# A change to a kernel

A Trainium2 kernel in raw Bass. Each change is traced through the code before it is run; then its result is given, and at the end why.

## The inputs

From the reference program:

~~~python
kernel_name = 'mk_gps_d2_gnn_r8_21a7ee'
~~~

The reference program's inputs, by name, type and shape:

~~~text
x: float32 [1250, 512]
src: int32 [20000]
dst: int32 [20000]
edge_attr_8: float32 [20000, 8]
L0_gnn_ln_g: float32 [512]
L0_gnn_ln_b: float32 [512]
L0_gnn_Wq: float32 [512, 512]
L0_gnn_bq: float32 [512]
L0_gnn_Wk: float32 [512, 512]
L0_gnn_bk: float32 [512]
L0_gnn_Wv: float32 [512, 512]
L0_gnn_bv: float32 [512]
L0_gnn_W1: float32 [512, 512]
L0_gnn_b1: float32 [512]
L0_gnn_W2: float32 [512, 512]
L0_gnn_b2: float32 [512]
L0_mix_Wqkv: float32 [1536, 512]
L0_mix_Wout: float32 [512, 512]
L0_mix_bout: float32 [512]
L0_ffn_Wg: float32 [512, 8]
L0_ffn_bg: float32 [8]
L0_ffn_W1: float32 [8, 512, 256]
L0_ffn_b1: float32 [8, 256]
L0_ffn_W2: float32 [8, 256, 512]
L0_ffn_b2: float32 [8, 512]
L1_gnn_W1l: float32 [512, 512]
L1_gnn_b1l: float32 [512]
L1_gnn_W1r: float32 [512, 512]
L1_gnn_W2l: float32 [512, 512]
L1_gnn_b2l: float32 [512]
L1_gnn_W2r: float32 [512, 512]
L1_gnn_ln1_w: float32 [512]
L1_gnn_ln1_b: float32 [512]
L1_gnn_ln2_w: float32 [512]
L1_gnn_ln2_b: float32 [512]
L1_mix_Wq: float32 [512, 512]
L1_mix_Wk: float32 [512, 512]
L1_mix_Wv: float32 [512, 512]
L1_mix_Wo: float32 [512, 512]
L1_mix_bo: float32 [512]
L1_mix_proj: float32 [266, 64]
L1_ffn_Wg: float32 [512, 16]
L1_ffn_bg: float32 [16]
L1_ffn_We: float32 [16, 512, 512]
L1_ffn_be: float32 [16, 512]
~~~

## The kernel

This version passes the check below. Parts that the changes do not touch are left out, as marked.

~~~python
from collections import namedtuple
from contextlib import ExitStack
import concourse.bass as bass
from concourse import mybir
import numpy as np
P = 128
N = 1250
D = 512
E = 20000
H = 8
HD = D // H
NT = 10
NP = NT * P
LAST = N - (NT - 1) * P
KC = D // P
GRP = [(0, 4), (4, 4), (8, 2)]
CH = [(0, 512), (512, 512), (1024, 256)]
EP = 125
# ... lines 19 to 25 left out
M = 266
MC = [(0, 128), (128, 128), (256, 10)]
# ... lines 28 to 62 left out
    return c, np.broadcast_to(np.arange(NP, dtype=np.float16), (P, NP)).copy()
class Build:
# ... lines 65 to 67 left out
    def over(self, name, new, shape, dt=F32, words=0):
        return self.nc.alloc_sbuf_tensor_at(f"s{self.stage}_{new}", shape, dt, offset=self.where[name] + 4 * words)
# ... lines 70 to 72 left out
        def sb(name, shape, dt=F32):
            self.where[name] = -(-nc.sbuf_base // 32) * 32
            return ctx.enter_context(nc.sbuf_tensor(f"s{n}_{name}", shape, dt))
# ... lines 76 to 84 left out
    def semaphore(self, name):
# ... lines 86 to 89 left out
    def link(ins):
        n[0] += 1
        ins.then_inc(sem, 1)
        eng.wait_ge(sem, n[0])
# ... lines 94 to 97 left out
    def take(self):
        n, k = self.n, len(self.banks)
        self.n += 1
        if n >= k:
            self.pe.wait_ge(self.free, n - k + 1)
        return self.banks[n % k]
    def done(self, ins):
        ins.then_inc(self.full, 1)
# ... lines 106 to 108 left out
    def take(self):
        self.n += 1
        self.eng.wait_ge(self.full, self.n)
        return self.banks[(self.n - 1) % len(self.banks)]
    def done(self, ins):
        ins.then_inc(self.free, 1)
    def all_done(self):
        self.eng.wait_ge(self.free, self.n)
def product(nc, dst, lhs, rhs, first=True, last=True):
# ... lines 118 to 124 left out
def chunks(w, c0=0, cw=D):
    return [w[:, c, c0:c0 + cw] for c in range(w.shape[1])]
def transposes(nc, fill, rows, ident, t0, nt, c):
    dst = fill.take()
    for t in range(nt):
        last = nc.tensor.transpose(dst[:, t * P:(t + 1) * P], rows[:, t0 + t, c * P:(c + 1) * P], ident)
    fill.done(last)
class Norm:
# ... lines 133 to 135 left out
    def stats(self, link, rows, stats_sem):
# ... lines 137 to 153 left out
    def apply(self, out, rows, t):
        return self.nc.scalar.activation(out[:, t, :], rows[:, t, :], ACT.Identity, scale=self.ln[:, 1, t:t + 1],
                                         bias=self.ln[:, 2, t:t + 1])
class RowNorm:
# ... lines 158 to 160 left out
    def stats(self, dve, link, rows, n):
# ... lines 162 to 176 left out
        return self.nc.scalar.activation(out, rows, ACT.Identity, scale=self.ln[:, n % 4, 2:3], bias=self.ln[:, n % 4, 3:4])
# ... lines 178 to 181 left out
def prepare(b, top):
    nc, a = b.nc, b.a
    psb, _, _ = b.tools(top, "")
    b.cst = psb("cst", [P, 1056 + BITS])
# ... lines 186 to 188 left out
    b.cols = psb("cols", [P, 28])
# ... lines 190 to 198 left out
    cst = b.cst
    ident = cst[:, 0:128]
    b.sort = top.enter_context(ExitStack())
    psb, _, so = b.tools(b.sort, "scattered")
# ... lines 203 to 208 left out
    with ExitStack() as ctx:
        sb, ps, s = b.tools(ctx, "cst_in iota_in x_in ids_in ew_in gb_in zeroed stats roots root2 scaled xn tp tp_free onehot "
                                "chain_v counted offs_ps based pairs mm mm_free ids rec_ready pad_ready zero_in "
                                "pad_out kv_sb consts lnb")
# ... lines 213 to 228 left out
        bias = sb("bias", [P, 2, D])
# ... lines 230 to 233 left out
        before = sb("before", [EP, EP], BF16)
# ... lines 235 to 240 left out
        bank = [ps(f"bank{i}", [P, D]) for i in range(8)]
# ... lines 242 to 298 left out
        def _(act):
            n = [0]
            def take():
                n[0] += 1
                act.wait_ge(s.tp, n[0])
                return bank[(n[0] - 1) % 4]
# ... lines 305 to 319 left out
            for t in range(NT):
                nc.scalar.activation(xn[:, t, :], b.R0[:, t, :], ACT.Identity, scale=ln[:, 1, t:t + 1],
                                     bias=ln[:, 2, t:t + 1]).then_inc(s.xn, 1)
            act.wait_ge(s.gb_in, 16)
            for t0, nt in GRP:
                for c in range(KC):
                    src = take()
                    cols = slice(t0 * P, (t0 + nt) * P)
# ... lines 328 to 444 left out
            def take():
                n[0] += 1
                if n[0] > 4:
                    pe.wait_ge(s.tp_free, n[0] - 4)
                return bank[(n[0] - 1) % 4]
# ... lines 450 to 508 left out
def linear_attention(b, top):
    nc, a, cst = b.nc, b.a, b.cst
    ident = cst[:, 0:128]
    with ExitStack() as ctx:
        sb, ps, s = b.tools(ctx, "fa fa_free fd fd_free kmax kexp qsub qexp qn v_in krow qT_in ctx_in cv ca "
                                "dst_oh dst_ps dst_sb deg_out deg_in degmax q_in")
# ... lines 515 to 527 left out
        cx = sb("cx", [P, KC, P])
# ... lines 529 to 541 left out
        bank = [ps(f"bank{i}", [P, D]) for i in range(8)]
# ... lines 543 to 636 left out
        def _(act):
# ... lines 638 to 649 left out
            for m in range(KC):
                act.wait_ge(s.kmax, m + 1)
                nc.scalar.activation(kT[:, m, 0:N], kT[:, m, 0:N], ACT.Exp, bias=nmax[:, m:m + 1],
                                     accum_out=ksum[:, m:m + 1]).then_inc(s.kexp, 1)
# ... lines 654 to 736 left out
def edge_scores(b, top):
    nc, a = b.nc, b.a
    psb, _, _ = b.tools(top, "")
# ... lines 740 to 742 left out
    b.den = psb("den", [P, NT, 3 * H])
    b.fold = top.enter_context(ExitStack())
    psb, _, _ = b.tools(b.fold, "")
# ... lines 746 to 748 left out
    psb, _, _ = b.tools(b.mid, "")
# ... lines 750 to 754 left out
    with ExitStack() as ctx:
        sb, ps, s = b.tools(ctx, "loaded loaded1 qh ql identb zeroed ids idsT dist away ohT qe prod red wv_in vs vs_free v_sb")
# ... lines 757 to 774 left out
        recs, W, cst = b.recs, b.W, b.cst
# ... lines 776 to 903 left out
def edge_softmax(b, top):
    nc, cst = b.nc, b.cst
    G = ST // 16
    with ExitStack() as ctx:
        sb, ps, s = b.tools(ctx, "c srep_s tpw tps evac ends sel selc carried squared minus back spread tb fin less fw fw_free row1")
# ... lines 909 to 913 left out
        T = sb("T", [P, G, P])
        M = [sb(f"M{q}", [P, G, P]) for q in range(2)]
# ... lines 916 to 924 left out
        bank = [ps(f"sb{i}", [P, D]) for i in range(8)]
        W, recs = b.W, b.recs
        ident = cst[:, 0:128]
# ... lines 928 to 936 left out
        def _(dve):
# ... lines 938 to 984 left out
            def subtract(n):
# ... lines 986 to 1064 left out
def edge_sums(b, top):
    nc = b.nc
    with ExitStack() as ctx:
        sb, ps, s = b.tools(ctx, "zeroed made0 made1 oh0 oh1 used ready kept counts rounded stored split cv")
# ... lines 1069 to 1125 left out
        def _(pe):
            for t, g in groups_of(b, pe):
# ... lines 1128 to 1133 left out
                den = acc[:, bass.ds(g & 1, 1), 2, 256:256 + 3 * H].rearrange("p s w -> p (s w)") if t else acc[:, 0, 2, 256:256 + 3 * H]
# ... lines 1135 to 1178 left out
def attention_out(b, top):
    nc, a, cst = b.nc, b.a, b.cst
    ident = cst[:, 0:128]
    b.route = top.enter_context(ExitStack())
    psb, _, _ = b.tools(b.route, "")
# ... lines 1184 to 1189 left out
    with ExitStack() as ctx:
        sb, ps, s = b.tools(ctx, "fa fa_free fd fd_free fv fv_half fv_free lg lg_free pf pf_free b_in listed routed g_in normed biased stats sd scaled xf cv cp "
                                "consts expd shifted sums hot inv rows stored kept w12h w12l woh wol wo_used mixh mixl vTl")
# ... lines 1193 to 1198 left out
        sb("gap", [P, 112])
# ... lines 1200 to 1203 left out
        bias = b.over("wr_in", "bias", [P, 2, D])
        mixh, mixl = b.over("wr_in", "mixh", [P, KC, P], F32R, D), b.over("xnT", "mixl", [P, KC, NP], F32R)
        rden = b.over("wr_in", "rden", [P, NT, H], F32, 2 * D)
# ... lines 1207 to 1209 left out
        ix8, two, mp = sb("ix8", [P, 8], U32), b.over("wr_in", "two", [P, NT, 2, EXP0], F32, 2 * D + 160), sb("mp", [P, 2, EXP0])
# ... lines 1211 to 1215 left out
        ends = sb("ends", [P, 2])
# ... lines 1217 to 1229 left out
        bank = [ps(f"bank{i}", [P, D]) for i in range(8)]
        _, _, z = b.tools(ctx, "xt xts hid hb gel ht hts sec ysb wl_in")
# ... lines 1232 to 1234 left out
        over = lambda name, shape, words: b.over("xnT", name, shape, F32, words)
# ... lines 1236 to 1249 left out
        def _(sp):
            sp.dma_start(bias[:, 0, :], bcast(a["L0_gnn_b2"])).then_inc(s.b_in, 16)
            sp.dma_start(bias[:, 1, :], bcast(a["L0_mix_bout"])).then_inc(s.b_in, 16)
            for c in range(KC):
                sp.dma_start(wo[:, c, :], a["L0_mix_WoutT"][c * P:(c + 1) * P, :]).then_inc(wo_in[c], 16)
            sp.dma_start(wg[:, :, :], row_chunks(a["L0_ffn_Wg"])).then_inc(s.g_in, 16)
            sp.dma_start(bg[:, :], bcast(a["L0_ffn_bg"])).then_inc(s.g_in, 16)
# ... lines 1257 to 1260 left out
            for t in range(NT):
# ... lines 1262 to 1265 left out
                sp.wait_ge(s.xf, t + 1)
# ... lines 1267 to 1279 left out
        def _(pool):
# ... lines 1281 to 1284 left out
            def mixed(t):
# ... lines 1286 to 1290 left out
                nc.gpsimd.tensor_tensor(mixl[:, :, t * P:(t + 1) * P], x, mixh[:, :, :], ALU.subtract).then_inc(s.mixl, 1)
            def biased(t):
                nc.gpsimd.tensor_tensor(R0[:, t, :], R0[:, t, :], bias[:, 0, :], ALU.add).then_inc(s.biased, 1)
# ... lines 1294 to 1307 left out
        def _(dve):
# ... lines 1309 to 1311 left out
            def weigh(t):
                v.tensor_tensor(vals[:, t, :].rearrange("p (h d) -> p h d", h=H), vals[:, t, :].rearrange("p (h d) -> p h d", h=H),
                                rden[:, t, :].unsqueeze(2).broadcast_to([P, H, HD]), ALU.mult).then_inc(s.normed, 1)
# ... lines 1315 to 1320 left out
            for c in range(KC):
                dve.wait_ge(s.w12h, c + 1)
                v.tensor_tensor(w12l[:, c, :], b.w12[:, c, :], w12h[:, c, :], ALU.subtract).then_inc(s.w12l, 1)
# ... lines 1324 to 1338 left out
            for c in range(KC):
                dve.wait_ge(s.woh, c + 1)
                v.tensor_tensor(wol[:, c, :], wo[:, c, :], woh[:, c, :], ALU.subtract).then_inc(s.wol, 1)
# ... lines 1342 to 1347 left out
            def choose(t):
                dve.wait_ge(s.lg, t + 1)
                if t == 0:
                    dve.wait_ge(s.g_in, 32)
# ... lines 1352 to 1358 left out
                if t == NT - 1:
                    link(v.tensor_tensor(late[:, :], two[:, t, 0, :], two[:, t, 1, :], ALU.add))
                    v.tensor_scalar(both[:, t, :], late[:, :], ends[:, 0:1], None, ALU.mult).then_inc(s.sums, 1)
                else:
                    v.tensor_tensor(both[:, t, :], two[:, t, 0, :], two[:, t, 1, :], ALU.add).then_inc(s.sums, 1)
# ... lines 1364 to 1447 left out
            v.tensor_tensor(lgs[:, :, :], lgs[:, :, :], top8[:, :, 0:1].broadcast_to([P, NT, EXP0]), ALU.subtract).then_inc(s.shifted, 1)
# ... lines 1449 to 1479 left out
        def _(act):
# ... lines 1481 to 1494 left out
            for t in range(NT + 1):
                if t:
                    norm.apply(act, vals[:, t - 1, :], R0[:, t - 1, :], t - 1).then_inc(s.xf, 1)
# ... lines 1498 to 1504 left out
            nc.scalar.activation(lgs[:, :, :], lgs[:, :, :], ACT.Exp).then_inc(s.expd, 1)
            nc.scalar.activation(b.best[:, :, :], b.best[:, :, :], ACT.Exp).then_inc(s.expd, 1)
# ... lines 1507 to 1532 left out
        def _(pe):
# ... lines 1534 to 1546 left out
            def counts(t):
                pe.wait_ge(s.sums, t + 1)
# ... lines 1549 to 1553 left out
            for t in range(2):
                pe.wait_ge(s.normed, t + 1)
# ... lines 1556 to 1558 left out
            pe.wait_ge(s.g_in, 32)
            for t in range(NT + 2):
# ... lines 1561 to 1566 left out
                if t < NT:
                    dst = fd.take()
                    pe.wait_ge(s.mixl, t + 1)
                    xh, xl = chunks(mixh, 0, P), tile(mixl, t)
                    product(nc, dst[:, :], xh + xl + xh, chunks(woh) * 2 + chunks(wol), last=False).then_inc(s.wo_used, 1)
                    pe.wait_ge(s.fv_free, t + 1)
                    xh, xl = chunks(vTh[t % 2], 0, P), chunks(vTl[t % 2], 0, P)
                    fd.done(product(nc, dst[:, :], xh + xl + xh, chunks(w12h) * 2 + chunks(w12l), first=False))
                if t + 2 < NT:
                    pe.wait_ge(s.normed, t + 3)
                    turn(fv, t + 2)
                if 1 <= t <= NT:
                    pe.wait_ge(s.xf, t)
# ... lines 1580 to 1645 left out
def sage(b, top):
    nc, a, cst = b.nc, b.a, b.cst
    ident = cst[:, 0:128]
    with ExitStack() as ctx:
        sb, ps, s = b.tools(ctx, "fa fa_free fy fy_half fy_free fd fd_free stats sd scaled xn z_in hn hw hb h1 cv  "
                                "mid at_in w_in b_in lnv_in x3a wv_in wk_in whi wll wrl xf xlo x_out xh xl wvh wvl wkh wkl fv fv_free b2_in c24 cbt cbs b_hi b_st bb bbs acc")
# ... lines 1652 to 1656 left out
        xhi = [sb(f"xhi{i}", [P, KC, P], F32R) for i in range(2)]
        xlo = [b.over("xnT", f"xlo{i}", [P, KC, P], F32R, (8 + i) * D) for i in range(2)]
# ... lines 1659 to 1666 left out
        bank = [ps(f"bank{i}", [P, D]) for i in range(8)]
        R0, xn, xnT, AT = b.R0, b.vals, b.xnT, b.AT
        GB = 4
        g_in = [b.semaphore(f"g_in{i}") for i in range(GB)]
# ... lines 1671 to 1677 left out
        T = [P, KC, NP]
        xh, xl = b.xh, b.xl = b.over("h", "xh", T, F32R), b.over("xnT", "xl", T, F32R)
        wv, wvl = b.over("w_reg", "wv", [P, KC, D]), b.over("w_reg", "wvl", [P, KC, D], F32R)
        wvh = sb("wvh", [P, KC, D], F32R)
        xf = b.over("wvh", "xf", [P, KC, P])
# ... lines 1683 to 1694 left out
        def _(sp):
# ... lines 1696 to 1719 left out
            sp.wait_ge(s.xlo, NT)
            for i, (c0, cw) in enumerate(CH):
                sp.dma_start(xnT[:, :, c0:c0 + cw], xT_dram[:, :, c0:c0 + cw]).then_inc(xT_in[i], 16)
# ... lines 1723 to 1725 left out
        def _(pe):
# ... lines 1727 to 1757 left out
            def parts(fill, t, high, low):
                pe.wait_ge(s.fa_free, NT + t + 1)
                pe.wait_ge(s.xlo, t + 1)
# ... lines 1761 to 1793 left out
            for t in range(NT):
                pe.wait_ge(s.xl, min(t // 4, len(CH) - 1) + 1)
# ... lines 1796 to 1798 left out
        def _(act):
# ... lines 1800 to 1804 left out
            def h_in(t):
                src = fa.take()
                if t:
                    act.wait_ge(s.xlo, t)
                nc.scalar.activation(xf[:, :, :], src[:, :].rearrange("p (c n) -> p c n", c=KC), ACT.Copy).then_inc(s.xf, 1)
# ... lines 1810 to 1829 left out
            for layer, rows in ((0, h), (1, xn)):
                if layer:
# ... lines 1832 to 1836 left out
                    act.wait_ge(s.xlo, NT)
                for t in range(NT + 1):
# ... lines 1839 to 1853 left out
                    if layer and 4 <= t < 4 + len(CH):
                        act.wait_ge(xT_in[t - 4], 16)
                        c0, cw = CH[t - 4]
                        nc.scalar.activation(xh[:, :, c0:c0 + cw], xnT[:, :, c0:c0 + cw], ACT.Copy).then_inc(s.xh, 1)
# ... lines 1858 to 1867 left out
        def _(dve):
# ... lines 1869 to 1874 left out
            v.tensor_tensor(comb3[:, :, EXP0:2 * EXP0], b.comb[:, :, :], comb3[:, :, 0:EXP0], ALU.subtract).then_inc(s.c24, 1)
# ... lines 1876 to 1882 left out
            def h_low(t):
# ... lines 1884 to 1886 left out
                v.tensor_tensor(xlo[t % 2][:, :, :], xf[:, :, :], xhi[t % 2][:, :, :], ALU.subtract).then_inc(s.xlo, 1)
# ... lines 1888 to 1896 left out
            def expert_sums(t):
                for k in range(2):
                    n = 2 * t + k
                    dve.wait_ge(g_in[n % GB], 16 * (n // GB + 1))
# ... lines 1901 to 1915 left out
            for layer, out in ((0, h), (1, xn)):
# ... lines 1917 to 1922 left out
                for t in range(NT + 3):
# ... lines 1924 to 1931 left out
                    if layer and 5 <= t < 5 + len(CH):
                        c0, cw = CH[t - 5]
                        dve.wait_ge(s.xh, t - 4)
                        v.tensor_tensor(xl[:, :, c0:c0 + cw], xnT[:, :, c0:c0 + cw], xh[:, :, c0:c0 + cw], ALU.subtract).then_inc(s.xl, 1)
                    if layer and t in (3, 4):
                        for c in range(2 * t - 6, 2 * t - 4):
                            dve.wait_ge(s.wvh, c + 1)
                            v.tensor_tensor(wvl[:, c, :], wv[:, c, :], wvh[:, c, :], ALU.subtract).then_inc(s.wvl, 1)
# ... lines 1940 to 1948 left out
            for c in range(KC):
                dve.wait_ge(s.wkh, c + 1)
                v.tensor_tensor(wkl[:, c, :], wk[:, c, :], wkh[:, c, :], ALU.subtract).then_inc(s.wkl, 1)
        @block.gpsimd
        def _(pool):
            for n in range(2 * NT):
                if n >= GB:
                    pool.wait_ge(s.acc, n - GB + 1)
                nc.gpsimd.indirect_dma_start(out=yg[n % GB], out_offset=None, in_=b.y_slots,
                                             in_offset=bass.IndirectOffsetOnAxis(ap=b.pos[:, n // 2, n % 2:n % 2 + 1], axis=0)
                                             ).then_inc(g_in[n % GB], 16)
            def w_low(c):
                pool.wait_ge(s.whi, c + 1)
                if c < KC:
                    nc.gpsimd.tensor_tensor(wll[:, c, :], wl[:, c, :], wlh[:, c, :], ALU.subtract).then_inc(s.wll, 1)
                else:
                    nc.gpsimd.tensor_tensor(wrl[c - KC], wr[c - KC], wrh[:, c - KC, :], ALU.subtract).then_inc(s.wrl, 1)
# ... lines 1966 to 1985 left out
def performer(b, top):
    nc, a, cst = b.nc, b.a, b.cst
    ident = cst[:, 0:128]
    EPS = 1e-4
    NORM = float(HD) ** -0.25
    VW = HD + 1
    with ExitStack() as ctx:
        sb, ps, s = b.tools(ctx, "w_in whs wls p_in p_zero ones_in bo biased cv "
# ... lines 1994 to 2000 stand in the diff
        sb("E0", [P, H * M])
        sb("sq_reg", [P, 4 * M])
        pj = sb("pj", [P, 2, M])
        sb("gap", [P, 8 * D - (H + 6) * M - 4])
        sb("xh_reg", [P, KC * NP])
        sb("v_reg", [P, NT * H * VW])
# ... lines 2007 to 2013 stand in the diff
        cT, ks = sb("cT", [P, H, M]), sb("ks", [P, H, M])
        assert b.where["E1"] == b.where_wkl and b.where["cT"] == b.where_wkh
        WH = [b.wkh, b.over("E0", "WqH", [P, KC, D], F32R), b.over("E1", "WoH", [P, KC, D], F32R)]
        WL = [b.wkl, b.over("E1", "WqL", [P, KC, D], F32R), b.over("cT", "WoL", [P, KC, D], F32R)]
        sq = [b.over("sq_reg", f"sq{i}", [P, D], F32, i * D) for i in range(2)]
        eq = [b.over("E0", "ef0", [P, 4, M]), b.over("E0", "ef1", [P, 4, M], F32, 4 * M), b.over("sq_reg", "ef2", [P, 4, M])]
        diag = sb("diag", [P, 2, NT, H])
        kmax, kb, qmax, qb, den, rd = (sb(n, [P, NT, H]) for n in ("kmax", "kb", "qmax", "qb", "den", "rd"))
        g1 = sb("g1", [P, 4])
# ... lines 2023 to 2028 stand in the diff
        sums, mean = sb("sums", [P, KC, NT]), sb("mean", [P, KC])
        sc, mx8, ix8 = sb("sc", [1, 3, EXP1]), sb("mx8", [1, 8]), sb("ix8", [1, 8], U32)
        total, gate = sb("total", [1, 2]), sb("gate", [P, 1])
        norm = RowNorm(nc, sb, "n", s.stats, s.sd, s.normed)
        xf, xfT = b.over("AT", "xf", [P, NT, D]), b.over("AT", "xfT", T, F32, KC * NP)
        fh, fl = b.over("AT", "fh", T, F32R), b.over("xnT", "fl", T, F32R)
        wes, weh, wel = b.over("AT", "wes", [P, KC, D], F32, 2 * KC * NP), b.over("E0", "weh", [P, KC, D], F32R), b.over("ks", "wel", [P, KC, D], F32R)
        y = b.over("vals", "y", [P, NT, D])
# ... lines 2037 to 2050 stand in the diff
                sp.dma_start(wst[:, :, :], row_chunks(a[W[i]])).then_inc(s.w_in, 16)
                if i == 0:
                    sp.dma_start(bo[:, :], bcast(a["L1_mix_bo"])).then_inc(s.bo, 16)
                    sp.dma_start(wg[:, :, :], row_chunks(a["L1_ffn_Wg"])).then_inc(s.g_in, 16)
                    sp.dma_start(bg[:, :], bcast(a["L1_ffn_bg"], 1)).then_inc(s.g_in, 16)
            sp.wait_ge(s.wls, 2)
            sp.wait_ge(s.idx, 1)
# ... lines 2058 to 2061 left out
            sp.dma_start(be[:, :], a["L1_ffn_be"][bass.ds(e, 1), :].broadcast_to([P, D])).then_inc(s.be_in, 16)
            for t in range(NT):
                sp.wait_ge(s.y, t + 1)
                sp.dma_start(b.out[t * P:t * P + valid(t), :], y[:valid(t), t, :]).then_inc(s.out_s, 16)
            sp.wait_ge(s.out_s, 16 * NT)
        @block.gpsimd
        def _(pool):
            g = nc.gpsimd
            g.memset(pj[:, :, :], 0.0).then_inc(s.p_zero, 1)
            def split(i):
                pool.wait_ge(s.w_in, 16 * (i + 1))
                g.tensor_copy(WH[i + 1][:, :, :], wst[:, :, :]).then_inc(s.whs, 1)
                pool.wait_ge(s.whs, i + 1)
                g.tensor_tensor(WL[i + 1][:, :, :], wst[:, :, :], WH[i + 1][:, :, :], ALU.subtract).then_inc(s.wls, 1)
            pool.wait_ge(s.bo, 16)
            for t in range(NT):
# ... lines 2078 to 2088 stand in the diff
        def dash_pair(nc, dsts, t, h):
            c, cols = h // 2, slice(t * P, (t + 1) * P)
            for i, dst in enumerate(dsts):
                half = slice(i * HD, (i + 1) * HD)
                last = nc.tensor.matmul(dst[:, 0:M], kf[half, c, cols], pj[half, i, :], start=True, stop=True)
            return last
        @block.tensor
        def _(pe):
            fs = Filler(pe, bank[0:4], s.fs, s.fs_free)
            dg = Filler(pe, bank[7:8], s.sq_used, s.dg_free)
            def transposed(i, x, nsq):
# ... lines 2100 to 2102 left out
                def squares(k):
                    m, (c0, cw) = k // len(CH), CH[k % len(CH)]
                    pe.wait_ge(s.sqs, nsq + k + 1)
                    for t in range(cw // P):
                        last = nc.tensor.matmul(dst2[:, (c0 // P + t) * H + 2 * m:(c0 // P + t) * H + 2 * m + 2],
                                                sq[k % 2][:, t * P:(t + 1) * P], cst[:, 648:650], start=True, stop=True)
                    last.then_inc(s.sq_used, 1)
                    return last
                for k in range(KC * len(CH)):
                    m, (c0, cw) = k // len(CH), CH[k % len(CH)]
                    dst = fs.take()
                    fs.done(product3(nc, dst[:, 0:cw], chunks(WH[i], m * P, P), chunks(WL[i], m * P, P),
                                     chunks(xh, c0, cw), chunks(xl, c0, cw)))
                    if k:
# ... lines 2117 to 2123 stand in the diff
                for h in range(0, H, 2):
                    dsts = [km.take(), km.take()]
                    dash_pair(nc, dsts, t, h).then_inc(s.km, 2)
            pe.wait_ge(s.ones_in, 1)
            gx = Filler(pe, bank[7:8], s.gx, s.gx_free)
            pe.wait_ge(s.dg_free, 1)
            pe.wait_ge(s.gm, 1)
            dst = gx.take()
            gx.done(nc.tensor.transpose(dst[0:1, 0:P], g1[:, 0:1], ident))
            pe.wait_ge(s.gm, 2)
            dst = gx.take()
            gx.done(nc.tensor.matmul(dst[:, 0:1], ones[0:1, :], gr[:, 0:1], start=True, stop=True))
# ... lines 2136 to 2138 left out
            for r in range(2):
                for t in range(NT + 2):
                    if t < NT:
                        for h in range(0, 4, 2):
                            dsts = [ek.take(), ek.take()]
                            dash_pair(nc, dsts, t, 4 * r + h).then_inc(s.ek, 2)
                    if r and t == 2:
                        pe.wait_ge(s.ctx_in, 4)
                    if t >= 2:
                        u, n = t - 2, r * NT + t - 2
                        pe.wait_ge(s.ekb, n + 1)
                        for h in range(4):
                            last = nc.tensor.matmul(bank[4 + h][:VW, 0:M], v32[:valid(u), u, 4 * r + h, :], eq[n % 3][:valid(u), h, :],
                                                    start=(u == 0), stop=(u == NT - 1), skip_group_check=True)
                        last.then_inc(s.used, 1)
# ... lines 2154 to 2164 stand in the diff
                kbf.done(nc.tensor.matmul(dst[:, 0:M], ones[HD:VW, :], cT[HD:VW, h, :], start=True, stop=True))
            pe.wait_ge(s.ct_free, 3)
            dg.n = 0
            transposed(1, None, KC * len(CH))
            pe.wait_ge(s.qin, 1)
            pe.wait_ge(s.fs_free, fs.n)
            pe.wait_ge(s.kb_in, H)
            pe.wait_ge(s.dg_free, 2)
# ... lines 2173 to 2208 stand in the diff
            tr = Filler(pe, bank[4:6], s.tr, s.tr_free)
            for t in range(NT + 2):
                if t < NT:
                    dst = fo.take()
                    fo.done(product3(nc, dst[:, :], tile(xh, t), tile(xl, t), chunks(WH[2]), chunks(WL[2])))
                if t >= 2:
                    pe.wait_ge(s.xf, t - 1)
                    dst = tr.take()
                    for c in range(KC):
                        last = nc.tensor.transpose(dst[:, c * P:(c + 1) * P], xf[:, t - 2, c * P:(c + 1) * P], ident)
                    tr.done(last)
            pe.wait_ge(s.g_in, 32)
            pe.wait_ge(s.mean, 1)
            product(nc, bank[6][0:1, 0:EXP1], [mean[:, c:c + 1] for c in range(KC)], chunks(wg, 0, EXP1)).then_inc(s.lgp, 1)
            pe.wait_ge(s.gate, 1)
            nc.tensor.matmul(bank[7][:, 0:1], ones[0:1, :], total[:, 1:2], start=True, stop=True).then_inc(s.gp, 1)
            pe.wait_ge(s.fo_free, NT)
            fe = Filler(pe, bank[0:4], s.fe, s.fe_free)
            for t in range(NT):
                dst = fe.take()
                cols = slice(t * P, (t + 1) * P)
                pe.wait_ge(s.xlo, t + 1)
                for c in range(KC):
                    if t == 0:
                        pe.wait_ge(s.wel, c + 1)
                    for n, (x, w) in enumerate(((fh, weh), (fl, weh), (fh, wel))):
                        last = nc.tensor.matmul(dst[:, :], x[:, c, cols], w[:, c, :], start=(c == 0 and n == 0), stop=(c == KC - 1 and n == 2))
                fe.done(last)
        @block.scalar
        def _(act):
            f = nc.scalar.activation
            fs = Emptier(act, bank[0:4], s.fs, s.fs_free)
            def transposed(nsq):
                for k in range(KC * len(CH)):
                    m, (c0, cw) = k // len(CH), CH[k % len(CH)]
# ... lines 2244 to 2246 left out
                    f(sq[k % 2][:, 0:cw], src[:, 0:cw], ACT.Square, scale=NORM).then_inc(s.sqs, 1)
                    fs.done(f(kf[:, m, c0:c0 + cw], src[:, 0:cw], ACT.Copy, scale=NORM))
# ... lines 2249 to 2251 left out
            for r in range(2):
                for t in range(NT):
                    n = r * NT + t
                    if n >= 3:
                        act.wait_ge(s.used, n - 2)
                    for h in range(4):
                        src = ek.take()
                        ek.done(f(eq[n % 3][:valid(t), h, :], src[:valid(t), 0:M], ACT.Exp, bias=kb[:valid(t), t, 4 * r + h:4 * r + h + 1]))
                act.wait_ge(s.used, (r + 1) * NT)
# ... lines 2261 to 2269 stand in the diff
                kbe.done(f(ks[:, h, :], src[:, 0:M], ACT.Copy))
# ... lines 2271 to 2297 stand in the diff
                    norm.root(act, t)
                if 1 <= t <= NT:
                    norm.apply(act, xf[:, t - 1, :], R0[:, t - 1, :], t - 1).then_inc(s.xf, 1)
                if t >= 3:
                    u = t - 3
                    src = tr.take()
                    for c in range(KC):
                        last = f(xfT[:, c, u * P:u * P + valid(u)], src[:, c * P:c * P + valid(u)], ACT.Copy, accum_out=sums[:, c, u:u + 1])
                    if valid(u) < P:
                        last = f(xfT[:, :, N:NP], src[:, :].rearrange("p (c n) -> p c n", c=KC)[:, :, valid(u):P], ACT.Copy)
                    tr.done(last)
            tr.all_done()
            act.sem_inc(s.sums, 1)
            for t in range(NT):
                f(fh[:, :, t * P:(t + 1) * P], xfT[:, :, t * P:(t + 1) * P], ACT.Copy).then_inc(s.xhi, 1)
            act.wait_ge(s.sc, 1)
            f(sc[:, 2, :], sc[:, 1, :], ACT.Exp).then_inc(s.ex, 1)
            for c in range(KC):
                act.wait_ge(we_in[c], 16)
                f(weh[:, c, :], wes[:, c, :], ACT.Copy).then_inc(s.weh, 1)
        @block.vector
        def _(dve):
            v = nc.vector
            link = chain(dve, s.cv)
            v.memset(ones[:, :], 1.0)
            link(v.memset(kmax[:, :, :], -BIG))
# ... lines 2324 to 2329 stand in the diff
                                ALU.mult).then_inc(s.dg_free, 1)
                dve.wait_ge(s.dg_free, i)
            half_norms(1)
            km = Emptier(dve, bank[0:6], s.km, s.km_free)
            for t in range(NT):
                for h in range(H):
                    src = km.take()
                    km.done(v.tensor_reduce(kmax[:valid(t), t, h:h + 1], src[:valid(t), 0:M], AX.X, ALU.max))
# ... lines 2338 to 2344 left out
            src = gx.take()
            gx.done(v.tensor_copy(g1[:, 1:2], src[:, 0:1]))
            gx.all_done()
            v.tensor_scalar(kb[:, :, :], diag[:, 0, :, :], -1.0, g1[:, 1:2], ALU.mult, ALU.subtract).then_inc(s.kbias, 1)
            for n in range(2 * NT):
                w = valid(n % NT)
# ... lines 2351 to 2388 stand in the diff
                src = fo.take()
                fo.done(v.tensor_tensor(R0[:, t, :], R0[:, t, :], src[:, :], ALU.add))
                fo.all_done()
                norm.stats(dve, link, R0[:, t, :], t)
                if t:
                    norm.scales(dve, link, t - 1)
            norm.scales(dve, link, NT - 1)
            dve.wait_ge(s.sums, 1)
            link(v.tensor_reduce(mean[:, :], sums[:, :, :], AX.X, ALU.add))
            v.tensor_scalar(mean[:, :], mean[:, :], 1.0 / N, None, ALU.mult).then_inc(s.mean, 1)
            dve.wait_ge(s.lgp, 1)
            link(v.tensor_tensor(sc[:, 0, :], bank[6][0:1, 0:EXP1], bg[:, :], ALU.add))
            link(v.max(mx8[:, :], sc[:, 0, :]))
            v.max_index(ix8[:, :], mx8[:, :], sc[:, 0, :]).then_inc(s.idx, 1)
            v.tensor_scalar(sc[:, 1, :], sc[:, 0, :], mx8[:, 0:1], None, ALU.subtract).then_inc(s.sc, 1)
            for t in range(NT):
                dve.wait_ge(s.xhi, t + 1)
                cols = slice(t * P, (t + 1) * P)
                v.tensor_tensor(fl[:, :, cols], xfT[:, :, cols], fh[:, :, cols], ALU.subtract).then_inc(s.xlo, 1)
            dve.wait_ge(s.ex, 1)
            link(v.tensor_reduce(total[:, 0:1], sc[:, 2, :], AX.X, ALU.add))
            v.reciprocal(total[:, 1:2], total[:, 0:1]).then_inc(s.gate, 1)
            dve.wait_ge(s.gp, 1)
            link(v.tensor_copy(gate[:, :], bank[7][:, 0:1]))
            for c in range(KC):
                dve.wait_ge(s.weh, c + 1)
                v.tensor_tensor(wel[:, c, :], wes[:, c, :], weh[:, c, :], ALU.subtract).then_inc(s.wel, 1)
            dve.wait_ge(s.be_in, 16)
            fe = Emptier(dve, bank[0:4], s.fe, s.fe_free)
# ... lines 2418 to 2455 left out
~~~

## The check

Each version is built for the chip and then run in the instruction-level simulator with its race detector on. The run must end, and the outputs must be finite and agree with the reference within bounds. A version can fail by a data race, a semaphore race, a deadlock, NaN or inf, wrong values, a read of memory that it has not written, or a refusal by the build. The simulator fills memory that was never written with NaN and refuses most reads of bytes that still belong to an earlier tile.

## Change 1, to the kernel above

~~~diff
--- before.py
+++ after.py
@@ -1994,7 +1994,7 @@
                                 "fs fs_free fk fk_free sqs sq_used dg_free qin "
                                 "km km_free gm gx gx_free kbias ek ek_free ekb ctx_in ct ct_free kb_ps kb_in "
                                 "dq dq_free kmx qbias rden scaled tq tq_free used oq_half oq_free fo fo_free o_in scr "
-                                "g_in stats sd normed xf tr tr_free sums mean lgp idx sc ex gate gp xhi xlo weh wel be_in fe fe_free y out_s")
+                                "g_in stats sd normed xf tr tr_free sums mean lgp idx sc ex gate gp xhi xlo weh wel be_in fe fe_free y out_s masked ends")
         T = [P, KC, NP]
         kf = b.over("AT", "kf", T, F32)
         wst = b.over("AT", "wst", [P, KC, D], F32, 2 * KC * NP)
@@ -2007,7 +2007,7 @@
         xh, xl, v32 = b.xh, b.xl, b.v32
         assert b.where["xh_reg"] == b.where_xh and b.where["v_reg"] == b.where_v32
         qp = [b.over("vals", f"qp{i}", [P, 3, D], F32, i * 3 * D) for i in range(2)]
-        cx = b.over("v_reg", "cx", [P, 36, HD])
+        cx = b.over("v_reg", "cx", [P, 24, HD])
         heads_of = lambda x, cw, i: x[:cw, 12 * i:12 * i + 12, :].rearrange("p (q b) d -> p q b d", b=3)[:, :, 0:3:2, :]
         placed = lambda x, cw, i, h: x[:cw, 12 * i + 3 * (h // 2) + h % 2:12 * i + 3 * (h // 2) + h % 2 + 2, :].rearrange("p b d -> p (b d)")
         sb("E1", [P, H * M])
@@ -2023,6 +2023,8 @@
         gr = sb("gr", [1, 4])
         ones = sb("ones", [P, P])
         scratch = sb("scratch", [P, M])
+        ends = b.over("v_reg", "ends", [20, H // 2, 2, HD], F32, 24 * HD)
+        mask = sb("mask", [20, 2])
         bo = b.over("AT", "bo", [P, D], F32, 2 * KC * NP + KC * D)
         we_in = [b.semaphore(f"we_in{c}") for c in range(KC)]
         wg, bg, be = sb("wg", [P, KC, EXP1]), sb("bg", [1, EXP1]), sb("be", [P, D])
@@ -2037,14 +2039,15 @@
         bank = [ps(f"bank{i}", [P, D]) for i in range(8)]
         R0 = b.R0
         valid = lambda t: P if t < NT - 1 else LAST
-        GH = [(t0, nt, h) for t0, nt in GRP for h in range(H)]
+        PAIRS = [(t0, q) for t0 in range(0, NT, 2) for q in range(H // 2)]
         block = ctx.enter_context(nc.Block())
         @block.sync
         def _(sp):
             W = ("L1_mix_Wq", "L1_mix_Wo")
             sp.wait_ge(s.p_zero, 1)
-            for i in range(2):
-                sp.dma_start(pj[i * HD:(i + 1) * HD, i, :], a["L1_mix_projT"]).then_inc(s.p_in, 16)
+            sp.dma_start(pj[0:HD, 0, :], a["L1_mix_projT"]).then_inc(s.p_in, 16)
+            sp.dma_start(pj[HD:P, 1, 0:10], a["L1_mix_projT"][:, 256:M]).then_inc(s.p_in, 16)
+            sp.dma_start(pj[HD:P, 1, 10:M], a["L1_mix_projT"][:, 0:256]).then_inc(s.p_in, 16)
             for i in range(2):
                 if i:
                     sp.wait_ge(s.wls, i)
@@ -2078,11 +2081,11 @@
                 g.tensor_tensor(R0[:, t, :], R0[:, t, :], bo[:, :], ALU.add).then_inc(s.biased, 1)
             pool.wait_ge(s.used, 2 * NT)
             split(0)
-            for k, (t0, nt, h) in enumerate(GH):
-                for t in range(nt):
-                    if t == 0:
-                        pool.wait_ge(s.rden, k + 1)
-                    g.tensor_scalar(eq[k % 3][:, t, :], eq[k % 3][:, t, :], EPS, rd[:, t0 + t, h:h + 1], ALU.add,
+            for k, (t0, q) in enumerate(PAIRS):
+                pool.wait_ge(s.rden, k + 1)
+                for n in range(4):
+                    h = 2 * q + n % 2
+                    g.tensor_scalar(eq[k % 3][:, n, :], eq[k % 3][:, n, :], EPS, rd[:, t0 + n // 2, h:h + 1], ALU.add,
                                     ALU.mult).then_inc(s.scaled, 1)
                 if k == 2:
                     split(1)
@@ -2117,7 +2120,7 @@
                         squares(k - 1)
                 squares(KC * len(CH) - 1)
             transposed(0, None, 0)
-            pe.wait_ge(s.p_in, 32)
+            pe.wait_ge(s.p_in, 48)
             pe.wait_ge(s.fs_free, fs.n)
             km = Filler(pe, bank[0:6], s.km, s.km_free)
             for t in range(NT):
@@ -2154,11 +2157,17 @@
             pe.wait_ge(s.ctx_in, 8)
             pe.wait_ge(s.ek_free, ek.n)
             ct = Filler(pe, bank[0:3], s.ct, s.ct_free)
-            for c0, cw in MC:
+            for c0, cw in MC[:2]:
                 dst = ct.take()
                 for h in range(H):
-                    last = nc.tensor.transpose(dst[:cw, h * HD:(h + 1) * HD], cT[:HD, h, c0:c0 + cw], ident[:HD, :HD])
+                    c = c0 + 10 * (h % 2)
+                    last = nc.tensor.transpose(dst[:cw, h * HD:(h + 1) * HD], cT[:HD, h, c:c + cw], ident[:HD, :HD])
                 ct.done(last)
+            dst = ct.take()
+            for q in range(H // 2):
+                two = cT[:HD, 2 * q:2 * q + 2, :].rearrange("p h m -> p (h m)")
+                last = nc.tensor.transpose(dst[:20, q * HD:(q + 1) * HD], two[:, 256:276], ident[:HD, :HD])
+            ct.done(last)
             kbf = Filler(pe, bank[4:7], s.kb_ps, s.kb_in)
             for h in range(H):
                 dst = kbf.take()
@@ -2173,36 +2182,38 @@
             dq = Filler(pe, bank[0:3], s.dq, s.dq_free)
             tq = Filler(pe, bank[3:6], s.tq, s.tq_free)
             oq = Filler(pe, bank[6:8], s.used, s.oq_free)
-            nq = 0
-            def dashes(k, tiles):
-                if k < len(GH):
-                    t0, nt, h = GH[k]
-                    for t in tiles[:max(0, nt - tiles[0])]:
-                        dst = dq.take()
-                        c, cols = h // 2, slice((t0 + t) * P, (t0 + t + 1) * P)
-                        dq.done(nc.tensor.matmul(dst[:, 0:M], kf[:, c, cols], pj[:, h % 2, :], start=True, stop=True))
-            for k in range(len(GH) + 3):
-                dashes(k, (0, 1, 2))
+            def dashes(k, t):
+                if k < len(PAIRS):
+                    t0, q = PAIRS[k]
+                    dsts = [dq.take(), dq.take()]
+                    dash_pair(nc, dsts, t0 + t, 2 * q).then_inc(s.dq, 2)
+            for k in range(len(PAIRS) + 3):
+                dashes(k, 0)
                 if k >= 3:
-                    t0, nt, h = GH[k - 3]
+                    t0, q = PAIRS[k - 3]
                     pe.wait_ge(s.tq_free, 3 * (k - 2))
-                    if h % 2 == 0:
-                        pair = oq.take()
+                    dst = oq.take()
                     xs = qp[(k - 3) % 2]
-                    for i, (_, cw) in enumerate(MC):
-                        last = nc.tensor.matmul(pair[:, 0:nt * P], placed(cx, cw, i, h), xs[:cw, i, 0:nt * P], start=(h % 2 == 0 and i == 0),
-                                                stop=(h % 2 == 1 and i == 2))
-                    last.then_inc(s.used, 1)
-                dashes(k, (3,))
-                if 2 <= k < len(GH) + 2:
-                    t0, nt, h = GH[k - 2]
-                    nq += nt
-                    pe.wait_ge(s.scaled, nq)
-                    for c0, cw in MC:
+                    for n in range(4):
+                        i, h = n // 2, n % 2
+                        nc.tensor.matmul(dst[:, 0:2 * P], placed(cx, P, i, 2 * q + h), xs[:, i, 2 * h * P:2 * (h + 1) * P], start=(n == 0), stop=False)
+                    oq.done(nc.tensor.matmul(dst[:, 0:2 * P], ends[:, q, :, :].rearrange("p b d -> p (b d)"), xs[:20, 2, 0:2 * P], start=False, stop=True))
+                dashes(k, 1)
+                if 2 <= k < len(PAIRS) + 2:
+                    e = eq[(k - 2) % 3]
+                    pe.wait_ge(s.scaled, 4 * (k - 1))
+                    for c0, cw in MC[:2]:
                         dst = tq.take()
-                        for t in range(nt):
-                            last = nc.tensor.transpose(dst[:cw, t * P:(t + 1) * P], eq[(k - 2) % 3][:, t, c0:c0 + cw], ident)
+                        for n in range(4):
+                            t, h = n // 2, n % 2
+                            c = c0 + 10 * h
+                            last = nc.tensor.transpose(dst[:, (2 * h + t) * P:(2 * h + t + 1) * P], e[:, n, c:c + cw], ident)
                         tq.done(last)
+                    dst = tq.take()
+                    for t in range(2):
+                        two = e[:, 2 * t:2 * t + 2, :].rearrange("p h m -> p (h m)")
+                        last = nc.tensor.transpose(dst[:20, t * P:(t + 1) * P], two[:, 256:276], ident)
+                    tq.done(last)
             pe.wait_ge(s.oq_free, oq.n)
             pe.wait_ge(s.wls, 2)
             fo = Filler(pe, bank[0:4], s.fo, s.fo_free)
@@ -2261,9 +2272,13 @@
                 for h in range(4):
                     f(cT[:VW, 4 * r + h, :], bank[4 + h][:VW, 0:M], ACT.Copy).then_inc(s.ctx_in, 1)
             ct = Emptier(act, bank[0:3], s.ct, s.ct_free)
-            for i, (_, cw) in enumerate(MC):
+            for i, (_, cw) in enumerate(MC[:2]):
                 src = ct.take()
                 ct.done(f(heads_of(cx, cw, i), src[:cw, :].rearrange("p (q b d) -> p q b d", q=4, b=2), ACT.Copy))
+            src = ct.take()[:20, 0:4 * HD].rearrange("p (q d) -> p q d", d=HD)
+            act.wait_ge(s.masked, 1)
+            f(ends[:, :, 0, :], src, ACT.Copy, scale=mask[:, 0:1]).then_inc(s.ends, 1)
+            ct.done(f(ends[:, :, 1, :], src, ACT.Copy, scale=mask[:, 1:2]))
             kbe = Emptier(act, bank[4:7], s.kb_ps, s.kb_in)
             for h in range(H):
                 src = kbe.take()
@@ -2271,27 +2286,25 @@
             transposed(KC * len(CH))
             dq = Emptier(act, bank[0:3], s.dq, s.dq_free)
             tq = Emptier(act, bank[3:6], s.tq, s.tq_free)
-            for k in range(len(GH) + 3):
-                if k < len(GH):
-                    t0, nt, h = GH[k]
+            for k in range(len(PAIRS) + 3):
+                if k < len(PAIRS):
+                    t0, q = PAIRS[k]
                     if k >= 3:
                         act.wait_ge(s.tq, 3 * (k - 2))
-                    for t in range(nt):
+                    for n in range(4):
                         act.wait_ge(s.qbias, dq.n + 1)
                         src = dq.take()
-                        dq.done(f(eq[k % 3][:, t, :], src[:, 0:M], ACT.Exp, bias=qb[:, t0 + t, h:h + 1]))
+                        dq.done(f(eq[k % 3][:, n, :], src[:, 0:M], ACT.Exp, bias=qb[:, t0 + n // 2, 2 * q + n % 2:2 * q + n % 2 + 1]))
                 if k >= 3:
-                    t0, nt, h = GH[k - 3]
-                    if h % 2:
-                        act.wait_ge(s.used, 2 * NT + k - 2)
-                        f(xh[:, h // 2, t0 * P:(t0 + nt) * P], bank[6 + ((k - 3) // 2) % 2][:, 0:nt * P], ACT.Copy).then_inc(s.oq_half, 1)
-                if 2 <= k < len(GH) + 2:
-                    t0, nt, h = GH[k - 2]
+                    t0, q = PAIRS[k - 3]
+                    act.wait_ge(s.used, 2 * NT + k - 2)
+                    f(xh[:, q, t0 * P:(t0 + 2) * P], bank[6 + (k - 3) % 2][:, 0:2 * P], ACT.Copy).then_inc(s.oq_half, 1)
+                if 2 <= k < len(PAIRS) + 2:
                     if k >= 4:
                         act.wait_ge(s.used, 2 * NT + k - 3)
-                    for i, (_, cw) in enumerate(MC):
+                    for i, (cw, w) in enumerate(((P, 4 * P), (P, 4 * P), (20, 2 * P))):
                         src = tq.take()
-                        tq.done(f(qp[(k - 2) % 2][:cw, i, 0:nt * P], src[:cw, 0:nt * P], ACT.Copy))
+                        tq.done(f(qp[k % 2][:cw, i, 0:w], src[:cw, 0:w], ACT.Copy))
             tr = Emptier(act, bank[4:6], s.tr, s.tr_free)
             for t in range(NT + 3):
                 if t < NT:
@@ -2324,6 +2337,8 @@
             one = ones[:, 0:NT * H].rearrange("p (t h w) -> p t h w", t=NT, h=H)
             link(v.tensor_copy(v32[:, :, :, HD:VW], one))
             dve.sem_inc(s.ones_in, 1)
+            v.tensor_scalar(mask[:, 0:1], cst[:20, 603:604], 10.0, None, ALU.is_lt)
+            v.tensor_scalar(mask[:, 1:2], cst[:20, 603:604], 10.0, None, ALU.is_ge).then_inc(s.masked, 1)
             def half_norms(i):
                 dve.wait_ge(s.sq_used, i * KC * len(CH))
                 v.tensor_scalar(diag[:, i - 1, :, :], bank[7][:, 0:NT * H].rearrange("p (t h) -> p t h", t=NT), 0.5, None,
@@ -2351,38 +2366,38 @@
                 dve.wait_ge(s.ek_free, 4 * n + 4)
                 v.tensor_scalar_add(eq[n % 3][:w, :, :], eq[n % 3][:w, :, :], EPS).then_inc(s.ekb, 1)
             dve.wait_ge(s.used, 2 * NT)
-            link(v.tensor_scalar(cx[:, 1:36:3, :], ones[:, 0:HD].unsqueeze(1).broadcast_to([P, 12, HD]), 0.0, None, ALU.mult))
+            link(v.tensor_scalar(cx[:, 1:24:3, :], ones[:, 0:HD].unsqueeze(1).broadcast_to([P, 8, HD]), 0.0, None, ALU.mult))
             dve.sem_inc(s.qin, 1)
             half_norms(2)
             dve.wait_ge(s.kb_in, H)
             oq = Emptier(dve, bank[6:8], s.oq_half, s.oq_free)
-            n, before = 0, 0
-            for k in range(len(GH) + 3):
-                if 1 <= k <= len(GH):
-                    t0, nt, h = GH[k - 1]
-                    before += nt
-                    dve.wait_ge(s.dq_free, before)
-                    for t in range(nt):
-                        if before - nt + t:
-                            dve.wait_ge(s.scr, before - nt + t)
-                        v.scalar_tensor_tensor(out=scratch[:, :], in0=eq[(k - 1) % 3][:, t, :], scalar=EPS, in1=ks[:, h, :],
-                                               op0=ALU.add, op1=ALU.mult, accum_out=den[:, t0 + t, h:h + 1]).then_inc(s.scr, 1)
-                    dve.wait_ge(s.scr, before)
-                    v.reciprocal(rd[:, t0:t0 + nt, h:h + 1], den[:, t0:t0 + nt, h:h + 1]).then_inc(s.rden, 1)
-                if k < len(GH):
-                    t0, nt, h = GH[k]
-                    for t in range(t0, t0 + nt):
+            n = 0
+            for k in range(len(PAIRS) + 3):
+                if 1 <= k <= len(PAIRS):
+                    t0, q = PAIRS[k - 1]
+                    dve.wait_ge(s.dq_free, 4 * k)
+                    for m in range(4):
+                        t, h = t0 + m // 2, 2 * q + m % 2
+                        if 4 * k - 4 + m:
+                            dve.wait_ge(s.scr, 4 * k - 4 + m)
+                        v.scalar_tensor_tensor(out=scratch[:, :], in0=eq[(k - 1) % 3][:, m, :], scalar=EPS, in1=ks[:, h, :],
+                                               op0=ALU.add, op1=ALU.mult, accum_out=den[:, t, h:h + 1]).then_inc(s.scr, 1)
+                    dve.wait_ge(s.scr, 4 * k)
+                    v.reciprocal(rd[:, t0:t0 + 2, 2 * q:2 * q + 2], den[:, t0:t0 + 2, 2 * q:2 * q + 2]).then_inc(s.rden, 1)
+                if k < len(PAIRS):
+                    t0, q = PAIRS[k]
+                    for m in range(4):
+                        t, h = t0 + m // 2, 2 * q + m % 2
                         n += 1
                         dve.wait_ge(s.dq, n)
                         v.tensor_reduce(qmax[:, t, h:h + 1], bank[(n - 1) % 3][:, 0:M], AX.X, ALU.max, negate=True).then_inc(s.kmx, 1)
                         dve.wait_ge(s.kmx, n)
                         v.tensor_tensor(qb[:, t, h:h + 1], qmax[:, t, h:h + 1], diag[:, 1, t, h:h + 1], ALU.subtract).then_inc(s.qbias, 1)
                 if k >= 3:
-                    t0, nt, h = GH[k - 3]
-                    if h % 2:
-                        src = oq.take()
-                        cols = slice(t0 * P, (t0 + nt) * P)
-                        oq.done(v.tensor_tensor(xl[:, h // 2, cols], src[:, 0:nt * P], xh[:, h // 2, cols], ALU.subtract))
+                    t0, q = PAIRS[k - 3]
+                    src = oq.take()
+                    cols = slice(t0 * P, (t0 + 2) * P)
+                    oq.done(v.tensor_tensor(xl[:, q, cols], src[:, 0:2 * P], xh[:, q, cols], ALU.subtract))
             fo = Emptier(dve, bank[0:4], s.fo, s.fo_free)
             for t in range(NT):
                 dve.wait_ge(s.biased, t + 1)
~~~

### Trace

1. The hunks in order.
 - Semaphores `masked` and `ends` are added.
 - `cx` shrinks from 36 to 24 blocks.
 - `ends` [20,4,2,64] is laid over `v_reg` at word 1536, and `mask` [20,2] is new.
 - `GH` becomes `PAIRS`: 5 values of t0 by 4 values of q, so 20 entries.
 - `pj` is loaded by three DMAs, its second half rotated by ten columns.
 - Pool scales four tiles per pair.
 - `p_in` is awaited at 48.
 - The `ct` transposes become two full chunks plus one 20-row chunk.
 - The PE query loop (banks 0-2 `dq`, 3-5 `tq`, 6-7 `oq`) is rewritten.
 - ACT fills `ends` and follows the new loop.
 - DVE makes `mask`, zeroes 8 blocks of `cx`, and follows the new loop.

2. `pj` load. The DMAs write `pj[0:HD, 0, :]`, then `pj[HD:P, 1, 0:10]` from features 256..265, then `pj[HD:P, 1, 10:M]` from 0..255. The widths 10 and 256 make 266. Each adds 16, so 48 means all three have landed, which is the full-count rule of the Trainium skill's DMA page. The memset is ordered before them by `sp.wait_ge(s.p_zero, 1)`. Odd heads now have rotated feature columns everywhere. Does any consumer mix rotated and plain order? `kmax` and `qmax` are maxima over all columns. The exponentials of odd keys give a rotated `cT`, and `ks` is copied from its row 64, so `eq*ks` multiplies matching features. The order is consistent.

3. Query dashes. The old form contracted 128 rows with a zero half of `pj`; `dash_pair` contracts rows 0..63 for the even head and 64..127 for the odd one, into two separate banks. Both operands start at the same partition. Different row tiles in one bank at once would collide, but `dsts` holds two consecutive banks of three, so they differ. `.then_inc(s.dq, 2)` sits on the second matmul; the TensorE page states that matmuls complete in program order, so both are covered.

4. Contexts, `ct`. For c0=0 and 128, `c = c0 + 10 * (h % 2)` gives odd slices 10..137 and 138..265, which are features 0..127 and 128..255. For the ends, `two[:, 256:276]` over the flattened 532 columns is even columns 256..265 then odd columns 0..9: features 256..265 of each. The output is [20,64] per q, columns q*64, 256 in all. Three takes use banks 0, 1, 2 without reuse, and ACT frees three, matching `pe.wait_ge(s.ct_free, 3)`.

5. `cx` layout. Each q has three blocks: even, zero, odd. `placed` gives blocks (0,1) for even and (1,2) for odd. With i in 0,1 the top index is 12+9+2=23, inside 24. `cx[:, 1:24:3, :]` picks 8 blocks, matching `[P, 8, HD]`, and `qin` covers the zeros. All 128 partitions are written since cw=128.

6. `ends`. Word 1536 = 24*64 is where `cx` ends; 512 words reach 2048, under 5200. Could it overwrite `v32` still being read? ACT passes `act.wait_ge(s.used, (r + 1) * NT)` for r=1 first, so all context matmuls are done. `src` is [20,4,64] and each output is [20,4,64]. Rows 0..9 must land in b=0 and 10..19 in b=1. The second activation carries `ct_free`; the first lacks a wait, but ScalarE is strict FIFO by the PSUM page, and PE waits for 3 before reading. `s.ends` has no printed waiter, which blocks nothing.

7. `mask`. `v.tensor_scalar(mask[:, 0:1], cst[:20, 603:604], 10.0, None, ALU.is_lt)` and the `is_ge` form write both columns; the second adds `masked`. VectorE is strict FIFO, so the count covers both, and ACT waits for it before the pointer scale. A [20,1] fp32 pointer scale is an ordinary ACTIVATE operand. Is column 603 the partition number? The lines filling `cst` are left out; the use fits an index column, and nothing printed contradicts it. SBUF growth is one small tile, placed after the two address asserts.

8. Query transposes. Tile n=2t+h is `e[:, n]`. The destination `(2 * h + t) * P` places even tiles at 0..255 and odd at 256..511, exactly one bank. The reader uses `xs[:, i, 2 * h * P:2 * (h + 1) * P]`, both tiles of that head. The third transpose takes `e[:, 2t:2t+2]` flattened, columns 256..275, into rows 0..19 at t*P. ACT copies widths 512, 512, 256 on 128, 128, 20 rows, and PE reads `xs[:20, 2, 0:2 * P]`. No unwritten byte of `qp` is read.

9. Output group. Four matmuls plus the `ends` matmul write the same `dst[:, 0:2 * P]`, with start only on n=0 and stop on the last. Row blocks of `ends` match rows of `qp`. The group is contiguous on PE and alone in its bank. `used` becomes 20+j+1 for pair j.

10. Counts on ACT. At k=3 it waits `used` 21 (pair 0) and reads bank 6; at k=22, 40 (pair 19) and bank 7. Before rewriting `qp[k % 2]`, k=4 waits 21, the previous user being pair 0. `eq[k % 3]` at k=3 waits `tq` 3, pair 0 transposed. `(k-2)%2` equals `k%2`. The reuse is ordered.

11. Counts on DVE and Pool. DVE at k waits `dq_free` 4k, then four accumulations with `scr` 4k-4+m, and a reciprocal over a 2x2 block after `scr` 4k. Pool at pair k waits `rden` k+1, so it cannot modify `eq` under the reads. PE waits `scaled` 4(k-1) for pair k-2, which is four per pair. Pool's `split(1)` after k=2 writes E1 and `cT`; `rden` 3 follows query dashes issued after `kb_in` and after the second `transposed`, so the readers of those bytes are finished.

12. Deadlock by hand. Does PE taking two banks at once stall? k=0: takes 0,1 free; takes 2,3 need `dq_free` 1, from a pair already issued. k=1: takes 4,5 need 2 and 3, tiles 1 and 2, issued. Middle, k=10: takes 40,41 need 38,39, exponentials of pair 9, which ACT reaches after `tq` 21 (pair 6, PE trip 8). PE then needs `tq_free` 24, ACT copies of pair 7 in ACT trip 9, whose transposes came in PE trip 9. `oq.take` needs six frees, pairs 0..5, DVE trip 8. Takes 42,43 need 40 and 41; tile 40 was issued by `dashes(10, 0)`. `scaled` 36 comes from DVE trip 9 through Pool. Last trips k=20..22 issue no dashes and drain; `oq_free` reaches 20 = `oq.n`. No cycle remains.

13. Bank sharing. DVE reads an `oq` bank only after `oq_half`, which ACT's copy raises; PE refills after `oq_free`. In a `dq` bank the order is PE, DVE reduce, `qbias`, ACT, `dq_free`. These chains order every pair of engines.

14. Weighing. No fault was found. The riskiest new access is the PE read of `ends`, closed by `pe.wait_ge(s.ct_free, 3)` behind `act.wait_ge(s.masked, 1)`. The remaining doubt is the content of column 603, whose filling is not printed. The forecast is a pass.

Verdict before the run: it passes the check (chance of passing: 84 in 100).

### Result

The version passed the check.

## Why change 1 passed

A near version read memory that it had not written, or went out of bounds:

~~~text
RuntimeError: Attempt to read data for sbuf tensor s14_xh_22815 (id: 230) accessed memory that's potentially conflicting with
  - s15_ends_25680 (line 69, 
~~~

From that version to this one:

~~~diff
--- before.py
+++ after.py
@@ -2008,5 +2008,5 @@
         assert b.where["xh_reg"] == b.where_xh and b.where["v_reg"] == b.where_v32
         qp = [b.over("vals", f"qp{i}", [P, 3, D], F32, i * 3 * D) for i in range(2)]
-        cx = b.over("v_reg", "cx", [P, 36, HD])
+        cx = b.over("v_reg", "cx", [P, 24, HD])
         heads_of = lambda x, cw, i: x[:cw, 12 * i:12 * i + 12, :].rearrange("p (q b) d -> p q b d", b=3)[:, :, 0:3:2, :]
         placed = lambda x, cw, i, h: x[:cw, 12 * i + 3 * (h // 2) + h % 2:12 * i + 3 * (h // 2) + h % 2 + 2, :].rearrange("p b d -> p (b d)")
@@ -2024,5 +2024,5 @@
         ones = sb("ones", [P, P])
         scratch = sb("scratch", [P, M])
-        ends = b.over("gap", "ends", [20, H // 2, 2, HD])
+        ends = b.over("v_reg", "ends", [20, H // 2, 2, HD], F32, 24 * HD)
         mask = sb("mask", [20, 2])
         bo = b.over("AT", "bo", [P, D], F32, 2 * KC * NP + KC * D)
@@ -2367,5 +2367,5 @@
                 v.tensor_scalar_add(eq[n % 3][:w, :, :], eq[n % 3][:w, :, :], EPS).then_inc(s.ekb, 1)
             dve.wait_ge(s.used, 2 * NT)
-            link(v.tensor_scalar(cx[:, 1:36:3, :], ones[:, 0:HD].unsqueeze(1).broadcast_to([P, 12, HD]), 0.0, None, ALU.mult))
+            link(v.tensor_scalar(cx[:, 1:24:3, :], ones[:, 0:HD].unsqueeze(1).broadcast_to([P, 8, HD]), 0.0, None, ALU.mult))
             dve.sem_inc(s.qin, 1)
             half_norms(2)
~~~

It holds because `ends` has room where it lies and its bytes are dead when it is written. It takes 4\*2\*64 = 512 words on 20 partitions. `v_reg` has 10\*8\*65 = 5200 words. `cx` at 24 blocks ends at word 1536, exactly where `ends` starts, so `ends` stops at 2048. The old `v32` contents there are finished with: ACT passes `act.wait_ge(s.used, (r + 1) * NT)` for r=1, at 20, before it writes.

The near version put `ends` over `gap`, sized `8 * D - (H + 6) * M - 4` = 4096 - 3724 - 4 = 368 words. It therefore ran 144 words past the end, into `xh_reg`, allocated next, which holds the earlier stage's `xh`. The message names exactly that pair: a read of `s14_xh` against `s15_ends`. The reading instruction is not named; likely it is a projection matmul of `transposed(1, None, KC * len(CH))`, which takes `chunks(xh, c0, cw)` after `ends` is filled.

Shrinking `cx` belongs to the same move: at 36 blocks it reached word 2304 and would cover `ends`. The rule comes from the code's sizes and the message: an overlay made by `over` must not, when it is written, cover bytes that are still to be read through another tensor, in its own region or in the one allocated next.

The trace in hindsight. Step 6 decided it: it added up 1536 plus 512 against 5200 and found the wait that retires `v32`. Step 5 supplied the end of `cx`. The closing step named the order of the `ends` read; the near run shows the extent mattered as much, and step 6 had covered that. Step 7 rested on left-out lines for column 603, and the passing run settles that the mask built from it gives right values in the simulator. The pass also settles there the deadlock and `used` counts of steps 10 and 12. Step 6's reliance on ACT order for the first `ends` activation passed the race detector; for the chip that is not run.

To carry over. When a new tile is laid over an existing region with `over`, add its words to its offset and compare with that region's declared size and with every other live overlay there, then find the wait that retires the old contents.
